# A change to a kernel

A Trainium2 kernel in raw Bass. Each change is traced through the code before it is run; then its result is given, and at the end why.

## The inputs

The reference program's inputs, by name, type and shape:

~~~text
L0_attn_a_x: float32 [32, 512, 256]
L0_attn_a_Wc_down: float32 [256, 128]
L0_attn_a_Wq_up: float32 [128, 256]
L0_attn_a_Wkv_up: float32 [128, 32]
L0_attn_a_Wc_proj: float32 [256, 256]
L0_attn_b_Wq: float32 [256, 256]
L0_attn_b_Wk: float32 [256, 256]
L0_attn_b_Wv: float32 [256, 256]
L0_attn_b_Wo: float32 [256, 256]
L0_ffn_wf: float32 [256, 256]
L0_ffn_uf: float32 [256, 256]
L0_ffn_bf: float32 [256]
L0_ffn_wi: float32 [256, 256]
L0_ffn_ui: float32 [256, 256]
L0_ffn_bi: float32 [256]
L0_ffn_wc: float32 [256, 256]
L0_ffn_uc: float32 [256, 256]
L0_ffn_bc: float32 [256]
L0_ffn_wo: float32 [256, 256]
L0_ffn_uo: float32 [256, 256]
L0_ffn_bo: float32 [256]
L0_ffn_in_c: float32 [256]
~~~

## The kernel

This version passes the check below. Parts that the changes do not touch are left out, as marked.

~~~python
from contextlib import ExitStack
from concourse import mybir
ALU = mybir.AluOpType
ACT = mybir.ActivationFunctionType
AX = mybir.AxisListType
F32 = mybir.dt.float32
F32R = mybir.dt.float32r
BF16 = mybir.dt.bfloat16
I32 = mybir.dt.int32
P = 128
NB = 32
T = 512
C = 256
KC = C // P
TB = T // P
H = 16
D = C // H
# ... lines 18 to 29 stand in the diff
W_KV = 14
NW = 15
# ... lines 32 to 45 stand in the diff
VW = D + 1
GW = 3 * VW + 32
LN_OPS = TB + 3 + 3 + 1 + 1 + TB
# ... lines 49 to 80 stand in the diff
UNIT_OF = {"q0": 0, "q1": 1, "kv": 2, "k0": 2, "k1": 3}
BIAS = ["b0", "b1"]
# ... lines 83 to 90 left out
for _ph in "AB":
    _all = [use for u in sorted(EVENTS[_ph]) for use in EVENTS[_ph][u]]
    STRETCHES += [(_ph + "pro0", 1, EARLY[_ph] + LATE[_ph]), (_ph + "pro1", 1, EARLY[_ph] + MAX0),
                  (_ph + "first", 1, [use for use in _all if use not in LAST]),
                  (_ph + "body", NB - 1, _all),
                  (_ph + "last", 1, LAST), (_ph + "bias", 1, BIAS)]
STRETCHES.append(("C", NB // XC, OUTC))
ROUNDS = {"E": (NB + 2, 0), "L": (NB + 1, 0), "A": (NB, 0), "M": (NB, UH), "V": (NB, 3)}
# ... lines 99 to 108 stand in the diff
    "c_sum": ("A", 6, 6), "c_new": ("A", 1, 1), "c_low": ("A", 1, 1),
    "max_full": ("M", UA, UA), "max_taken": ("M", UA, UA),
}
def freed(u, buffers):
    return u - buffers + 1 if u >= buffers else max(v for v in range(UA) if v % buffers == u) + 1 - UA
# ... lines 114 to 119 left out
class Pass:
    def __init__(self, name):
        self.name = name
        self.shared = name == "A"
        self.split = SPLIT[name]
        self.first = steps(name, *LAST, "move3")
        self.all = steps(name)
    def round(self, use, b):
        if use in LAST:
            return b - 1
        if use in EARLY[self.name]:
            return b + 2
        return b if use in ["y0", "y1", "y2", "move3"] + MAX1 else b + 1
    def val(self, sem, n, k):
        kind, ra, rb = RATES[sem]
        rounds, more = ROUNDS[kind]
# ... lines 136 to 139 left out
class Work:
    def __init__(self, key, it=0):
        self.order, self.start, self.base, self.it = ORDER[key] + (it,)
    def slot(self, use):
        return (self.start + self.order.index(use)) % 2
    def count(self, slot, k):
        return self.it * (len(self.order) // 2) + (self.base[slot] + k)
    def nth(self, use):
        return self.order.index(use) // 2
# ... lines 149 to 156 left out
def build(nc, x, wts, cols, bo_rows, out):
    ctx = ExitStack()
    with ctx:
        def sb(name, shape, dt=F32):
            return ctx.enter_context(nc.sbuf_tensor(name, shape, dt))
        def sem(name):
# ... lines 163 to 169 stand in the diff
        wh = sb("wh", [P, W_COLS], F32R)
        wl = sb("wl", [P, W_COLS], F32R)
        x_in = sb("x_in", [P, TB, C])
        x_res = sb("x_res", [P, TB, C])
        xn = sb("xn", [P, TB, C])
        xT_h = sb("xT_h", [P, KC, T], F32R)
# ... lines 176 to 185 stand in the diff
        y_raw = sb("y_raw", [P, 2, T])
        tok = sb("tok", [P, TB, C])
        tT_h = sb("tT_h", [P, KC, T], F32R)
        tT_l = sb("tT_l", [P, KC, T], F32R)
        x_new = sb("x_new", [P, TB, C])
        gate = sb("gate", [P, 3, KC, T])
        cell = sb("cell", [P, KC, T])
        c_h = sb("c_h", [P, KC, T], F32R)
        c_l = sb("c_l", [P, KC, T], F32R)
# ... lines 195 to 201 stand in the diff
        power = sb("power", [P, TB])
        ident = sb("ident", [P, P])
        ident_b = sb("ident_b", [P, P], BF16)
        neg_mask = sb("neg_mask", [P, P], BF16)
        tick = sb("tick", [1, 1 + P_BUFS])
        col = sb("col", [P, 8])
        bo_sb = sb("bo_sb", [P, C])
        ps_exp = ctx.enter_context(nc.psum_tensor("ps_exp", [P, EXP_BANKS, 512], F32))
        ps_max = ctx.enter_context(nc.psum_tensor("ps_max", [P, MAX_BANKS, 512], F32))
        ps_y = ctx.enter_context(nc.psum_tensor("ps_y", [P, 512], F32))
        ps_w = ctx.enter_context(nc.psum_tensor("ps_w", [P, 2, 512], F32))
        S = {name: sem(name) for name in RATES}
        work_full = [sem(f"work_full{i}") for i in range(2)]
        work_free = [sem(f"work_free{i}") for i in range(2)]
        zeroed, consts, ident_cast = sem("zeroed"), sem("consts"), sem("ident_cast")
        w_raw = [sem(f"w_raw{i}") for i in range(6)]
        w_high, w_low = sem("w_high"), sem("w_low")
        small_loaded, col_half = sem("small_loaded"), sem("col_half")
        c_start = sem("c_start")
        c_loaded = [sem(f"c_loaded{i}") for i in range(XC)]
        ln_c = sem("ln_c")
        high_c, tanh_c, sum_c = sem("high_c"), sem("tanh_c"), sem("sum_c")
        out_stored = [sem(f"out_stored{i}") for i in range(XC)]
# ... lines 225 to 231 stand in the diff
        block = ctx.enter_context(nc.Block())
        def wait(eng, ph, name, n, k):
            value = ph.val(name, n, k)
            if isinstance(value, int) and value <= 0:
                return
            eng.wait_ge(S[name], value)
        def wait_full(eng, w, use):
            eng.wait_ge(work_full[w.slot(use)], w.count(w.slot(use), w.nth(use) + 1))
        def wait_read(eng, w, *uses, bank_of=None):
            need = {}
            for use in uses:
                if bank_of and w.order.index(use) > w.order.index(bank_of):
                    need = {slot: max(need.get(slot, 0), 0) for slot in range(2)}
                    continue
                need[w.slot(use)] = max(need.get(w.slot(use), 0), w.nth(use) + 1)
            if bank_of:
                need[w.slot(bank_of)] = max(need.get(w.slot(bank_of), 0), w.nth(bank_of))
            for slot, k in need.items():
                value = w.count(slot, k)
# ... lines 251 to 259 stand in the diff
        def _(sp):
            sp.dma_start(col[:, :], cols).then_inc(small_loaded, 16)
            sp.dma_start(bo_sb[:, :], bo_rows).then_inc(small_loaded, 16)
            for i in range(NW):
                if i >= 6:
                    sp.wait_ge(w_low, i - 5)
                sp.dma_start(gate[:, (i % 6) // 2, i % 2, :], wts[i]).then_inc(w_raw[i % 6], 16)
            def load(ph, b):
                sp.dma_start(x_in[:, :, :], (x_v if ph.shared else x1_v)[b]).then_inc(S["x_loaded"], 16)
            def load_residual(ph, b):
                if not ph.shared:
                    wait(sp, ph, "x2_stored", b, 16)
                sp.dma_start(x_res[:, :, :], (x_v if ph.shared else x1_v)[b]).then_inc(S["xres_loaded"], 16)
# ... lines 273 to 302 stand in the diff
            def attention(ph, b, w, first=False, last=False):
                wait(sp, ph, "ln_x", b + 1, LN_OPS)
                if not ph.shared:
# ... lines 306 to 308 left out
                wait(sp, ph, "scores_full", b, 0)
                stack_half(ph, b, 1)
# ... lines 311 to 318 stand in the diff
                if not ph.shared and not last:
                    store_x2(ph, b + 2)
                max_rows(ph, b + 1, 0, w, MAX0)
            for ph in (pass_a, pass_b):
# ... lines 323 to 325 left out
                for n in range(2):
                    load(ph, n)
                    if not ph.shared:
# ... lines 329 to 336 stand in the diff
                            wait(sp, ph, "ln_x2", 0, LN_OPS)
                            wait(sp, ph, "x2_stored", 0, 16)
                max_rows(ph, 0, 0, Work(ph.name + "pro1"), MAX0)
                attention(ph, 0, Work(ph.name + "first"), first=True)
# ... lines 341 to 345 left out
            wait(sp, pass_b, "x_stored", NB - 1, 16)
            wait(sp, pass_b, "ln_x2", NB + 1, LN_OPS)
            wait(sp, pass_b, "ln_a", NB - 1, LN_OPS)
            wait(sp, pass_b, "y_copied", NB - 1, 4)
            wait_read(sp, Work("Bbias"), *BIAS)
            for i in range(XC):
                sp.dma_start(x_c[i], x3_v[i]).then_inc(c_loaded[i], 16)
            def store_c(t, last=False):
                for i in range(XC):
                    sp.wait_ge(sum_c, 2 * XC * t + (2 * i + 2))
                    sp.dma_start(out_v[XC * t + i], x_c[i]).then_inc(out_stored[i], 16)
                    if not last:
                        sp.wait_ge(out_stored[i], 16 * t + 16)
                        sp.dma_start(x_c[i], x3_v[XC * t + (XC + i)]).then_inc(c_loaded[i], 16)
            with sp.Fori(0, NB // XC - 1) as t:
                store_c(t)
            store_c(NB // XC - 1, last=True)
# ... lines 363 to 371 stand in the diff
            pool.memset(ident[:, :], 0.0).then_inc(zeroed, 1)
            pool.memset(neg_mask[:, :], 0.0).then_inc(zeroed, 1)
            pool.memset(tick[:, :], 0.0)
# ... lines 375 to 395 stand in the diff
                wait(pool, ph, "exp_done", t, u + 1)
                at = 1 + u % P_BUFS
                pool.tensor_tensor(tick[:, at:at + 1], tick[:, 0:1], tick[:, 0:1], ALU.mult)
                pr = probs[:, u % P_BUFS, 0:n * width].rearrange("p (h n) -> p h n", h=n)[:, :, 0:P]
# ... lines 400 to 407 left out
            def attention(ph, b, table):
                for u in range(UA):
                    mask(ph, b, u)
# ... lines 411 to 425 stand in the diff
                with pool.Fori(0, NB - 1) as t:
                    attention(ph, t + 1, ph.all)
                rstd_of(ph, NB - 1, "post")
# ... lines 429 to 442 left out
        def _(act):
            act.wait_ge(small_loaded, 32)
            act.activation(col[:, 0:4], col[:, 0:4], ACT.Copy, scale=0.5).then_inc(col_half, 1)
            act.activation(col[:, 6:8], col[:, 6:8], ACT.Copy, scale=2.0).then_inc(col_half, 1)
            act.wait_ge(col_half, 2)
            def copy_high(ph, w, use, dst, name):
                wait_full(act, w, use)
                act.activation(dst, ps_w[:, w.slot(use), :], ACT.Copy).then_inc(S[name], 1)
            def first_part(ph, n, w, use):
                unit = UNIT_OF[use]
                wait(act, ph, f"written{unit % 2}", n, 0)
                wait_full(act, w, use)
                if use == "kv":
# ... lines 456 to 465 stand in the diff
                    wait(act, ph, "v_moved", n, 0)
                wait_full(act, w, use)
                bank = ps_w[:, w.slot(use), :]
                if ph.shared:
                    src, dst = bank[:, 0:2 * P].rearrange("p (b n) -> p b n", b=2)[:, :, D:2 * D], \
                        v_next[:, 2 * i:2 * i + 2, 0, :]
                else:
                    src, dst = bank, v_next[:, 2 * i:2 * i + 2, :, :].rearrange("p b h d -> p (b h d)")
                ins = act.activation(dst, src, ACT.Copy)
# ... lines 475 to 481 stand in the diff
            def exps(ph, t, u):
                heads, _, width = EXP_UNITS[u % NU]
                used = len(heads) * width
                wait(act, ph, "pv_done", t, quads_freed(u, P_BUFS))
                wait(act, ph, "scores_full", t, u + 1)
                act.activation(probs[:, u % P_BUFS, 0:used], ps_exp[:, u % EXP_BANKS, 0:used], ACT.Exp)\
                    .then_inc(S["exp_done"], 1)
            def copy_y(ph, t, g):
                wait(act, ph, "pv_done", t, NQ * (g + 1))
                act.activation(y_raw[:, g % 2, :], ps_y[:, :], ACT.Copy).then_inc(S["y_copied"], 1)
            def gates(ph, n, w, use):
                m, g = divmod(int(use[1]), 3)
                wait_full(act, w, use)
                act.activation(gate[:, g, m, :], ps_w[:, w.slot(use), :], ACT.Tanh,
                               bias=col[:, 2 * g + m:2 * g + m + 1], scale=0.5 if g < 2 else 1.0)\
                    .then_inc(work_free[w.slot(use)], 1)
            def step(ph, b, w, use):
# ... lines 499 to 505 left out
                elif use == "lat":
                    copy_high(ph, w, use, lat_h[:, :], "high_l")
                elif use[1] == "T":
                    copy_high(ph, w, use, tT_h[:, int(use[-1]), :], "high_a")
                elif use[0] == "h":
# ... lines 511 to 518 stand in the diff
                    values(ph, n, w, use)
                elif use[0] == "m":
                    max_high(ph, n, w, use)
                elif use[0] == "g":
# ... lines 523 to 560 left out
        def _(dve):
            for i in range(NW):
                dve.wait_ge(w_raw[i % 6], 16 * (i // 6 + 1))
                raw = gate[:, (i % 6) // 2, i % 2, :]
                cut = slice(512 * i, min(512 * i + 512, W_COLS))
                raw = raw[:, 0:cut.stop - cut.start]
# ... lines 567 to 573 stand in the diff
            def first_state(n):
                done = 4 * n
                dve.memset(cell[:, :, :], 0.0).then_inc(c_start, 1)
# ... lines 577 to 586 left out
            def token_sums(src, s, first=0, end=TB):
                for b in range(first, end):
                    dve.bn_stats(stats[:, b, :], src[:, b, :]).then_inc(s, 1)
# ... lines 590 to 603 left out
            def norm_apply(src, dst, s, count):
                mean, y = ln_t[:, 3, :], ln_t[:, 2, :]
                dve.wait_ge(s, count(TB + 8))
                for b in range(TB):
                    dve.tensor_scalar(dst[:, b, :], src[:, b, :], mean[:, b:b + 1], y[:, b:b + 1],
                                      ALU.subtract, ALU.mult).then_inc(s, 1)
            def low(ph, w, use, dst, high, name, n, k):
                wait(dve, ph, name, n, k)
                dve.tensor_tensor(dst, ps_w[:, w.slot(use), :], high.bitcast(F32), ALU.subtract)\
                    .then_inc(work_free[w.slot(use)], 1)
            def take_max(ph, n, half, u):
                heads, qb, width = MAX_UNITS[u % NU]
                h0 = 8 * half + 4 * (u // NU) + heads[0]
                k = len(heads)
                wait(dve, ph, "max_full", n, half * UH + u + 1)
                dve.tensor_reduce(neg_max[:, qb, h0:h0 + k],
                                  ps_max[:, u % MAX_BANKS, 0:k * width].rearrange("p (h n) -> p h n", h=k),
                                  AX.X, ALU.max, negate=True).then_inc(S["max_taken"], 1)
            def max_low(ph, n, w, use):
# ... lines 623 to 629 stand in the diff
                norm_sums(S["ln_x"], lambda k: ph.val("ln_x", n, k))
            def add_bias(ph, n, w, use, first):
                i = int(use[1])
                if i == 0 and not first:
                    wait(dve, ph, "x_stored", n - 2, 0)
                wait_full(dve, w, use)
                dve.tensor_tensor(x_new[:, 2 * i:2 * i + 2, :].rearrange("p b c -> p (b c)"),
                                  ps_w[:, w.slot(use), :],
                                  c_bias[:, 2 * i:2 * i + 2, :].rearrange("p b c -> p (b c)"), ALU.add)\
                    .then_inc(work_free[w.slot(use)], 1)
            def ln_x2(ph, n):
# ... lines 641 to 646 left out
                token_sums(x_in, S["ln_x2"])
                norm_sums(S["ln_x2"], lambda k: ph.val("ln_x2", n, k))
# ... lines 649 to 657 stand in the diff
                if g == 0:
                    wait_read(dve, w, "v0", "v1")
                wait(dve, ph, "pv_done", n, NQ * (g + 1) - NQ * GROUPS)
                heads = 1 if ph.shared else 4
                src = v_next[:, :, 0:1, :] if ph.shared else v_next[:, :, 4 * g:4 * g + heads, :]
                dve.tensor_copy(v_heads[g][:, :, 0:heads, 0:D], src).then_inc(S["v_moved"], 1)
            def normalise(ph, t, w, g):
                use = f"y{g}"
                wait_full(dve, w, use)
                bank = ps_w[:, w.slot(use), :].rearrange("p (b j d) -> p b j d", b=TB, j=4)
                dve.reciprocal(inv[:, g % 2, :, :], bank[:, :, :, D]).then_inc(S["inv_sum"], 1)
                wait(dve, ph, "inv_sum", t, g + 1)
                dve.tensor_tensor(tok[:, :, 64 * g:64 * g + 64].rearrange("p b (j d) -> p b j d", d=D),
                                  bank[:, :, :, 0:D], inv[:, g % 2, :, :].unsqueeze(3).to_broadcast([P, TB, 4, D]),
                                  ALU.mult).then_inc(work_free[w.slot(use)], 1)
            def post(ph, n, w):
# ... lines 674 to 746 left out
            for ph in (pass_a, pass_b):
# ... lines 748 to 766 left out
                for i in range(2):
                    use = BIAS[i]
                    wait_full(dve, w, use)
                    for b in range(2):
                        ins = dve.tensor_tensor(c_bias[:, 2 * i + b, :], ps_w[:, w.slot(use), b * C:(b + 1) * C],
# ... lines 772 to 782 left out
            def out_c(t, w, last=False):
                for i in range(XC):
                    for k in range(KC):
                        use = f"cT{i}{k}"
                        dve.wait_ge(high_c, 2 * XC * t + (2 * i + k + 1))
                        dve.tensor_tensor(turned_c[i % 2][1][:, k, :], ps_w[:, w.slot(use), :],
                                          turned_c[i % 2][0][:, k, :].bitcast(F32), ALU.subtract)\
                            .then_inc(work_free[w.slot(use)], 1)
                    if not (last and i == XC - 1):
                        norm_ahead(t, i + 1)
                    for half in range(2):
                        use = f"ch{i}{half}"
                        wait_full(dve, w, use)
                        dve.tensor_tensor(h_c[i][:, 2 * half:2 * half + 2, :],
                                          ps_w[:, w.slot(use), :].rearrange("p (b c) -> p b c", c=C),
                                          c_bias[:, 2 * half:2 * half + 2, :], ALU.add)\
                            .then_inc(work_free[w.slot(use)], 1)
            norm_ahead(0, 0)
            with dve.Fori(0, NB // XC - 1) as t:
                out_c(t, Work("C", t))
# ... lines 803 to 809 stand in the diff
                n = 3 * len(terms)
                i = 0
                for lh, ll, rh, rl in terms:
                    for a, b in ((lh, rh), (lh, rl), (ll, rh)):
                        ins = pe.matmul(dst, a, b, start=first and i == 0, stop=last and i == n - 1)
# ... lines 815 to 819 left out
            def filled(ins, w, use):
                ins.then_inc(work_full[w.slot(use)], 1)
            def turn(w, use, src, k, *made):
                bank = claim(w, use, *made)
                for b in range(TB):
                    ins = pe.transpose(bank[:, b * P:(b + 1) * P], src[:, b, k * P:(k + 1) * P], ident[:, :])
                filled(ins, w, use)
            def by_token(w, use, i, hi, lo, tile, *made):
                bank = claim(w, use, *made)
                for b in range(2):
                    blk = slice((2 * i + b) * P, (2 * i + b + 1) * P)
                    ins = exact(bank[:, b * C:(b + 1) * C],
# ... lines 832 to 838 left out
            def parts_of_x(ph, n, w, use):
                if ph.shared:
# ... lines 841 to 843 left out
                    if use == "lat":
                        bank = claim(w, use, *made)
                        ins = exact(bank, [(wh[:, cut + k * P:cut + (k + 1) * P], wl[:, cut + k * P:cut + (k + 1) * P],
                                            xT_h[:, k, :], xT_l[:, k, :]) for k in range(KC)])
                    else:
                        bank = claim(w, use, *made)
                        ins = exact(bank, [(wh[:, cut:cut + P], wl[:, cut:cut + P],
                                            lat_h[:, :], lat_l[:, :])])
                else:
                    bank = claim(w, use, "x2T0", "x2T1")
                    ins = by_width(w, use, int(use[1]), W_BQ if use[0] == "q" else W_BK, xT_h, xT_l, bank)
                filled(ins, w, use)
            def values(ph, n, w, use):
                i = int(use[1])
                if ph.shared:
                    wait(pe, ph, "kv_copied", n, 1)
                    bank = claim(w, use)
                    for b in range(2):
                        blk = slice((2 * i + b) * P, (2 * i + b + 1) * P)
                        ins = pe.transpose(bank[:, b * P:(b + 1) * P], kv_sb[:, blk], ident[:, :])
                    filled(ins, w, use)
# ... lines 865 to 881 stand in the diff
                bank = claim(w, use)
                for b in range(2):
                    ins = pe.transpose(bank[0:8, b * P:(b + 1) * P],
# ... lines 885 to 902 stand in the diff
                g, q = u // NU, QUAD_END[u % NU]
# ... lines 904 to 907 left out
                for unit in QUADS[q]:
                    heads, kb, width = EXP_UNITS[unit]
                    at = (g * NU + unit) % P_BUFS
                    for i, j in enumerate(heads):
                        v = 0 if ph.shared else VW * j
                        ins = pe.matmul(ps_y[32 * j:32 * j + 32, T - width:T], v_sb[:, kb, g, v:v + 32],
                                        probs[:, at, i * width:(i + 1) * width],
                                        start=(kb == 0), stop=(kb == TB - 1))
                ins.then_inc(S["pv_done"], 1)
            def turn_y(ph, t, w, g):
                use = f"y{g}"
                wait(pe, ph, "y_copied", t, g + 1)
                bank = claim(w, use)
                for b in range(TB):
                    ins = pe.transpose(bank[:, b * P:(b + 1) * P], y_raw[:, g % 2, b * P:(b + 1) * P], ident[:, :])
# ... lines 923 to 1009 left out
    def get(name):
        return np.asarray(inputs["L0_" + name])
# ... lines 1012 to 1018 left out
    for at, name in ((W_F, "ffn_wf"), (U_F, "ffn_uf"), (W_I, "ffn_wi"), (U_I, "ffn_ui"), (W_G, "ffn_wc"),
                     (U_G, "ffn_uc"), (W_O, "ffn_wo"), (U_O, "ffn_uo"), (W_BQ, "attn_b_Wq"), (W_BK, "attn_b_Wk"),
                     (W_BV, "attn_b_Wv"), (W_BO, "attn_b_Wo")):
# ... lines 1022 to 1037 left out
~~~

## The check

Each version is built for the chip and then run in the instruction-level simulator with its race detector on. The run must end, and the outputs must be finite and agree with the reference within bounds. A version can fail by a data race, a semaphore race, a deadlock, NaN or inf, wrong values, a read of memory that it has not written, or a refusal by the build. The simulator fills memory that was never written with NaN and refuses most reads of bytes that still belong to an earlier tile.

## Change 1, to the kernel above

~~~diff
--- before.py
+++ after.py
@@ -18,12 +18,12 @@
 SCALE = 0.25
 EPS = 1e-5
 NEG = -1e30
-Q_PARTS = (0, 1, 2, 0, 1, 0)
-K_PARTS = (2, 1, 0, 1, 0, 0)
-Q_RUNS = ((0, 0, 3), (3, 0, 2), (5, 0, 1))
-K_RUNS = ((0, 0, 3), (3, 1, 2), (5, 2, 1))
-ROWS = D * len(Q_PARTS)
+Q_RUNS = ((0, 0, 1), (1, 0, 2))
+K_RUNS = ((0, 0, 2), (2, 0, 1))
+ROWS = D * 3
 STACK = ROWS + 2
+SIDE = P // 2
+SIDES = (0, 1)
 W_DOWN_Q, W_PROJ = 0, 1
 W_F, U_F, W_I, U_I, W_G, U_G, W_O, U_O = range(2, 10)
 W_BQ, W_BK, W_BV, W_BO = range(10, 14)
@@ -32,14 +32,14 @@
 W_COLS = (NW - 1) * 512 + P
 GATES = ((W_F, U_F), (W_I, U_I), (W_G, U_G))
 EXP_UNITS = [((j,), 0, 512) for j in range(4)] + [((j,), 1, 384) for j in range(4)] + \
-            [((0, 1), 2, 256), ((2, 3), 2, 256), ((0, 1, 2, 3), 3, 128)]
+            [((0, 2), 2, 256), ((1, 3), 2, 256), ((0, 2), 3, 128), ((1, 3), 3, 128)]
 MAX_UNITS = [((j,), 3, 512) for j in range(4)] + [((j,), 2, 384) for j in range(4)] + \
-            [((0, 1), 1, 256), ((2, 3), 1, 256), ((0, 1, 2, 3), 0, 128)]
+            [((0, 2), 1, 256), ((1, 3), 1, 256), ((0, 2), 0, 128), ((1, 3), 0, 128)]
 NU = len(EXP_UNITS)
 UA = 4 * NU
 UH = 2 * NU
 EXP_BANKS, MAX_BANKS, P_BUFS, PV_LAG = 3, 2, 8, 3
-QUADS = [(0, 1, 2, 3), (4, 5, 6, 7), (8, 9), (10,)]
+QUADS = [(0, 1, 2, 3), (4, 5, 6, 7), (8, 9), (10, 11)]
 NQ = len(QUADS)
 GROUPS = 4
 QUAD_END = {units[-1]: q for q, units in enumerate(QUADS)}
@@ -49,32 +49,31 @@
 LN_COUNT = {"lnx": "ln_x", "ln2": "ln_x2", "post": "ln_a"}
 MAX0, MAX1 = ["m00", "m01"], ["m10", "m11"]
 EVENTS = {
-    "A": {0: ["lat"], 2: ["q0"], 4: ["q0+", "y3", "move3"], 5: ["kv"], 6: ["kv+", "yT0", "yT1"],
-          8: ["o0", "o1", "post"], 9: ["v0"], 10: ["v1"], 11: ["q1"], 12: ["q1+", "post+"], 13: ["sT0", "sT1"],
-          16: ["g0-", "g0", "y0"], 18: ["move0"], 19: MAX1, 20: ["g1-", "g1", "lnx"], 23: ["g2-"],
-          24: ["g2", "lnx+", "y1"], 26: ["move1"], 29: ["g3-", "g3", "c0"], 31: ["g4-", "g4"],
-          35: ["g5-", "g5"], 36: ["y2", "move2"], 38: MAX0, 39: ["xT0", "xT1"], 41: ["c1", "state"]},
-    "B": {0: ["x2T0", "x2T1"], 2: ["q0"], 4: ["q0+", "y3", "move3", "k0"], 6: ["k0+", "yT0"], 7: ["yT1", "q1"],
-          8: ["q1+", "o0", "o1", "post"], 9: ["v0"], 10: ["v1"], 13: ["post+", "k1"],
-          14: ["k1+", "sT0", "sT1"], 16: ["g0-"], 17: ["y0", "move0", "g0"], 19: MAX1, 20: ["g1-"],
-          21: ["g1", "lnx"], 23: ["g2-"], 24: ["g2", "lnx+"], 25: ["xT0", "xT1"], 26: ["y1", "move1"],
-          27: ["h0", "h1"], 28: ["c0"], 29: ["g3-", "ln2"], 30: ["g3"], 31: ["g4-", "g4", "ln2+"],
-          37: ["y2", "move2"], 38: MAX0, 39: ["g5-", "g5"], 41: ["c1"], 42: ["state"]},
+    "A": {0: ["lat"], 2: ["q0"], 4: ["y3", "move3"], 5: ["kv"], 7: ["yT0", "yT1"], 9: ["o0", "o1", "post"],
+          10: ["v0"], 11: ["v1"], 12: ["q1"], 13: ["post+"], 14: ["sT0", "sT1"], 17: ["g0-", "g0", "y0"],
+          20: ["move0"], 21: [*MAX1], 22: ["g1-", "g1", "lnx"], 25: ["g2-"], 26: ["g2", "lnx+", "y1"], 28: ["move1"],
+          32: ["g3-", "g3", "c0"], 34: ["g4-", "g4"], 38: ["g5-", "g5"], 39: ["y2", "move2"], 41: [*MAX0],
+          43: ["xT0", "xT1"], 45: ["c1", "state"]},
+    "B": {0: ["x2T0", "x2T1"], 2: ["q0"], 4: ["y3", "move3", "k0"], 7: ["yT0"], 8: ["yT1", "q1"],
+          9: ["o0", "o1", "post"], 10: ["v0"], 11: ["v1"], 14: ["post+", "k1"], 15: ["sT0", "sT1"], 17: ["g0-"],
+          19: ["y0", "move0", "g0"], 21: [*MAX1], 22: ["g1-"], 23: ["g1", "lnx"], 25: ["g2-"], 26: ["g2", "lnx+"],
+          27: ["xT0", "xT1"], 28: ["y1", "move1"], 29: ["h0", "h1"], 31: ["c0"], 32: ["g3-", "ln2"], 33: ["g3"],
+          34: ["g4-", "g4", "ln2+"], 40: ["y2", "move2"], 41: [*MAX0], 43: ["g5-", "g5"], 45: ["c1"], 46: ["state"]},
 }
 MAX_SLOTS = {
-    "A": {5: 2, 6: 3, 7: 1, 8: 2, 10: 1, 11: 1, 13: 2, 14: 3, 15: 1, 16: 2, 17: 2, 18: 2, 25: 1, 26: 1,
-          27: 2, 28: 3, 29: 2, 30: 2, 31: 2, 32: 2, 33: 2, 34: 2, 35: 2, 36: 1},
-    "B": {4: 2, 6: 2, 7: 2, 8: 2, 10: 1, 11: 1, 12: 1, 13: 1, 14: 2, 16: 1, 17: 3, 18: 4, 25: 1, 26: 2,
-          27: 2, 28: 2, 29: 2, 30: 1, 33: 1, 34: 3, 35: 3, 36: 4, 37: 1},
+    "A": {5: 1, 6: 1, 7: 1, 9: 1, 11: 1, 13: 1, 15: 1, 16: 1, 17: 1, 18: 1, 19: 1, 20: 1,
+          27: 1, 28: 1, 29: 1, 30: 1, 31: 1, 32: 1, 33: 1, 34: 1, 35: 1, 36: 1, 37: 1, 38: 1},
+    "B": {4: 1, 6: 1, 7: 1, 8: 1, 10: 1, 12: 1, 14: 1, 16: 1, 17: 1, 18: 1, 19: 1, 20: 1,
+          27: 1, 28: 1, 29: 1, 30: 1, 31: 1, 32: 1, 36: 1, 37: 1, 38: 1, 39: 2, 40: 1},
 }
 def max_units(name, slot):
-    first = sum(k for s, k in MAX_SLOTS[name].items() if s < slot)
-    return [(1, i) if i < UH else (0, i - UH) for i in range(first, first + MAX_SLOTS[name].get(slot, 0))]
+    first = sum(2 * k for s, k in MAX_SLOTS[name].items() if s < slot)
+    return [(1, i) if i < UH else (0, i - UH) for i in range(first, first + 2 * MAX_SLOTS[name].get(slot, 0))]
 LAST = ["y3", "yT0", "yT1", "o0", "o1", "post", "post+", "sT0", "sT1", "g0-", "g0", "g1-", "g1", "g2-", "g2",
         "c0", "g3-", "g3", "g4-", "g4", "g5-", "g5", "c1", "state"]
 EARLY = {"A": ["lnx", "lnx+", "xT0", "xT1"], "B": ["lnx", "lnx+", "xT0", "xT1", "h0", "h1", "ln2", "ln2+"]}
-LATE = {"A": ["lat", "q0", "q0+", "kv", "kv+", "v0", "v1", "q1", "q1+"],
-        "B": ["x2T0", "x2T1", "q0", "q0+", "k0", "k0+", "q1", "q1+", "v0", "v1", "k1", "k1+"]}
+LATE = {"A": ["lat", "q0", "kv", "v0", "v1", "q1"],
+        "B": ["x2T0", "x2T1", "q0", "k0", "q1", "v0", "v1", "k1"]}
 MOVES = ["move0", "move1", "move2", "move3"]
 NOT_ON_ACT = MOVES + ["c0", "c1", "state"] + [use + more for use in LN_COUNT for more in ("", "+")]
 SPLIT = {"A": ["q0", "kv", "q1"], "B": ["q0", "k0", "q1", "k1"]}
@@ -99,10 +98,10 @@
 RATES = {
     "x_loaded": ("E", 16, 16), "ln_x": ("E", LN_OPS, LN_OPS), "ln_x2": ("E", 0, LN_OPS),
     "high_e": ("E", 2, 2), "h_tanh": ("E", 0, 2), "x2_sum": ("E", 0, 2), "x2_stored": ("A", 0, 16),
-    "high_l": ("L", 1, 2), "part1": ("L", 3, 4), "part2": ("L", 3, 4), "part3": ("L", 3, 4),
+    "high_l": ("L", 1, 2), "part1": ("L", 3, 4),
     "kv_copied": ("L", 1, 0),
-    "written0": ("L", 96, 96), "written1": ("L", 48, 96), "stacked0": ("L", 96, 96), "stacked1": ("A", 96, 96),
-    "m_high0": ("L", 2, 2), "m_high1": ("A", 2, 2), "m_loaded0": ("L", 32, 32), "m_loaded1": ("A", 32, 32),
+    "written0": ("L", 64, 64), "written1": ("L", 32, 64), "stacked0": ("L", 128, 128), "stacked1": ("A", 128, 128),
+    "m_high0": ("L", 2, 2), "m_high1": ("A", 2, 2), "m_loaded0": ("L", 64, 64), "m_loaded1": ("A", 64, 64),
     "scores_full": ("A", UA, UA), "exp_done": ("A", UA, UA), "masked": ("A", UA, UA), "pv_done": ("A", GROUPS * NQ, GROUPS * NQ),
     "y_copied": ("A", 4, 4), "inv_sum": ("A", 4, 4), "high_a": ("A", 4, 4), "v_moved": ("V", 4, 4),
     "xres_loaded": ("A", 16, 16), "x_stored": ("A", 16, 16), "ln_a": ("A", LN_OPS, LN_OPS),
@@ -163,7 +162,7 @@
             return ctx.enter_context(nc.semaphore(name))
         x1_dram = nc.dram_tensor("x1_dram", (NB, T, C), F32, kind="Internal").ap()
         x3_dram = nc.dram_tensor("x3_dram", (NB, T, C), F32, kind="Internal").ap()
-        scratch = nc.dram_tensor("scratch", (2, 2, 3, D, 8, T), BF16, kind="Internal").ap()
+        scratch = nc.dram_tensor("scratch", (2, 2, 2, D, 8, T), F32, kind="Internal").ap()
         def tokens(a):
             return a.rearrange("b (t p) c -> b p t c", p=P)
         x_v, x1_v, x3_v, out_v = tokens(x), tokens(x1_dram), tokens(x3_dram), tokens(out)
@@ -176,10 +175,9 @@
         xT_l = sb("xT_l", [P, KC, T], F32R)
         lat_h = sb("lat_h", [P, T], F32R)
         lat_l = sb("lat_l", [P, T], F32R)
-        parts = sb("parts", [P, 4, 3, T], BF16)
-        rest = sb("rest", [P, 2, T])
-        qs = sb("qs", [P, H, T], BF16)
-        ks = sb("ks", [P, H, T], BF16)
+        parts = sb("parts", [P, 4, 2, T], F32R)
+        qs = sb("qs", [P, H // 2, T], F32R)
+        ks = sb("ks", [P, H // 2, T], F32R)
         v_next = sb("v_next", [P, TB, H, D])
         v_sb = sb("v_sb", [P, TB, GROUPS, GW])
         probs = sb("probs", [P, P_BUFS, 512])
@@ -195,7 +193,8 @@
         c_bias = sb("c_bias", [P, TB, C])
         kv_sb = c_bias[:, 0:2, :].rearrange("p b c -> p (b c)")
         neg_max = sb("neg_max", [P, TB, H])
-        m_part = [sb(f"m_part{i}", [8, 2, T // 2], BF16) for i in range(2)]
+        m_both = sb("m_both", [40, 2, T // 2], F32R)
+        m_part = [m_both[0:8, :, :], m_both[32:40, :, :]]
         inv = sb("inv", [P, 2, TB, 4])
         stats = sb("stats", [P, TB, 6])
         ln_t = sb("ln_t", [P, 6, TB])
@@ -225,7 +224,7 @@
         v_heads = [v_sb[:, :, g, 0:4 * VW].rearrange("p b (h d) -> p b h d", d=VW) for g in range(GROUPS)]
         def by_tokens(a):
             return a.rearrange("p k (a c) -> p (k a) c", c=C)
-        x_c = (x_in[:, :, :], x_res[:, :, :], by_tokens(y_raw[:, :, :]), by_tokens(rest[:, :, :]))
+        x_c = (x_in[:, :, :], x_res[:, :, :], by_tokens(y_raw[:, :, :]), by_tokens(parts[:, 0, :, :].bitcast(F32)))
         h_c = (x_new[:, :, :],) + tuple(by_tokens(gate[:, g, :, :]) for g in range(3))
         norm_c = (xn, tok)
         turned_c = ((xT_h, xT_l), (tT_h, tT_l))
@@ -251,9 +250,11 @@
                 if not (isinstance(value, int) and value == 0):
                     eng.wait_ge(work_free[slot], value)
         def part(unit, i):
-            return parts[:, unit, i if unit < 2 else 2 - i, :]
-        def k_head(ph, head):
-            return head - head % 8 if ph.shared else head
+            return parts[:, unit, i, :]
+        def rows_of(head, n):
+            return slice(SIDE * (head % 2), SIDE * (head % 2) + n)
+        def k_pair(ph, head):
+            return 4 * (head // 8) if ph.shared else head // 2
         pass_a, pass_b = Pass("A"), Pass("B")
         nc.disable_value_cache = True
         @block.sync
@@ -273,30 +274,34 @@
             def store_x2(ph, n):
                 wait(sp, ph, "x2_sum", n, 2)
                 sp.dma_start(x1_v[n], x_in[:, :, :]).then_inc(S["x2_stored"], 16)
-            def write_half(ph, n, half):
+            def write_half(ph, n, half, w):
                 wait(sp, ph, f"stacked{half}", n, 0)
                 if ph.shared and half == 0:
                     wait(sp, ph, "stacked1", n, 0)
                 for k in range(1 if ph.shared and half else 2):
-                    unit = half + 2 * k
-                    wait(sp, ph, "part3", n, 2 * half + k + 1)
+                    wait_read(sp, w, f"q{half}" if k == 0 else "kv" if ph.shared else f"k{half}")
                     heads = 1 if ph.shared and k else 8
-                    for i in range(3):
+                    for i in range(2):
                         sp.dma_start(scratch[half, k, i, :, 0:heads, :].rearrange("d g n -> g d n"),
-                                     parts[0:D * heads, unit, i, :]).then_inc(S[f"written{half}"], 16)
+                                     parts[0:D * heads, half + 2 * k, i, :].bitcast(F32)).then_inc(S[f"written{half}"], 16)
             def stack_half(ph, n, half):
-                wait(sp, ph, f"written{half}", n, 48 if ph.shared and half else 96)
+                wait(sp, ph, f"written{half}", n, 32 if ph.shared and half else 64)
                 for k, (dst, runs) in enumerate(((qs, Q_RUNS), (ks, K_RUNS))):
-                    heads = 1 if ph.shared and k else 8
-                    for at, first, blocks in runs:
-                        sp.dma_start(dst[D * at:D * (at + blocks), 8 * half:8 * half + heads, :],
-                                     scratch[0 if ph.shared and k else half, k, first:first + blocks, :, 0:heads, :]
-                                     .rearrange("j d g n -> (j d) g n")).then_inc(S[f"stacked{half}"], 16)
+                    one = ph.shared and k
+                    for side in SIDES:
+                        heads = slice(0, 1) if one else slice(side, 8, 2)
+                        pairs = slice(4 * half, 4 * half + (1 if one else 4))
+                        for at, first, blocks in runs:
+                            sp.dma_start(dst[SIDE * side + D * at:SIDE * side + D * (at + blocks), pairs, :].bitcast(F32),
+                                         scratch[0 if one else half, k, first:first + blocks, :, heads, :]
+                                         .rearrange("j d g n -> (j d) g n")).then_inc(S[f"stacked{half}"], 16)
             def max_rows(ph, n, half, w, uses):
                 wait_read(sp, w, *uses)
                 for i in range(2):
-                    sp.dma_start(qs[ROWS + i:ROWS + i + 1, 8 * half:8 * half + 8, :],
-                                 m_part[i][:, :, :]).then_inc(S[f"m_loaded{half}"], 16)
+                    for side in SIDES:
+                        at = SIDE * side + ROWS + i
+                        sp.dma_start(qs[at:at + 1, 4 * half:4 * half + 4, :].bitcast(F32),
+                                     m_part[i][side:8:2, :, :].bitcast(F32)).then_inc(S[f"m_loaded{half}"], 16)
             def store(ph, b, w):
                 wait_read(sp, w, "o0", "o1")
                 sp.dma_start((x1_v if ph.shared else x3_v)[b], x_new[:, :, :]).then_inc(S["x_stored"], 16)
@@ -311,8 +316,8 @@
                 if not first:
                     store(ph, b - 1, w)
                     load_residual(ph, b)
-                write_half(ph, b + 1, 0)
-                write_half(ph, b + 1, 1)
+                write_half(ph, b + 1, 0, w)
+                write_half(ph, b + 1, 1, w)
                 max_rows(ph, b, 1, w, MAX1)
                 wait(sp, ph, "scores_full", b, UH)
                 stack_half(ph, b + 1, 0)
@@ -329,8 +334,8 @@
                         store_x2(ph, n)
                     if n == 0:
                         load_residual(ph, 0)
-                        write_half(ph, 0, 0)
-                        write_half(ph, 0, 1)
+                        write_half(ph, 0, 0, Work(ph.name + "pro0"))
+                        write_half(ph, 0, 1, Work(ph.name + "pro0"))
                         stack_half(ph, 0, 0)
                         wait(sp, ph, "ln_x", 0, LN_OPS)
                         if not ph.shared:
@@ -363,9 +368,9 @@
             for i in range(XC):
                 sp.wait_ge(out_stored[i], 16 * (NB // XC))
             for i in range(2):
-                wait(sp, pass_b, f"written{i}", NB, 96)
-            wait(sp, pass_b, "stacked0", NB, 96)
-            wait(sp, pass_b, "m_loaded0", NB, 32)
+                wait(sp, pass_b, f"written{i}", NB, 64)
+            wait(sp, pass_b, "stacked0", NB, 128)
+            wait(sp, pass_b, "m_loaded0", NB, 64)
         nc.disable_value_cache = False
         @block.gpsimd
         def _(pool):
@@ -375,21 +380,16 @@
             pool.memset(power[:, :], -0.5)
             pool.memset(v_sb[:, :, :, :], 0.0).then_inc(zeroed, 1)
             pool.wait_ge(zeroed, 3)
-            pool.memset(ks[ROWS:P, :, :], 1.0).then_inc(consts, 1)
-            pool.wait_ge(consts, 1)
+            for side in SIDES:
+                pool.memset(ks[SIDE * side + 32:SIDE * side + SIDE, :, :].bitcast(F32), 1.0).then_inc(consts, 1)
+            pool.wait_ge(consts, 2)
             for g in range(GROUPS):
                 pool.memset(v_heads[g][:, :, :, D:D + 1], 1.0).then_inc(consts, 1)
             pool.affine_select(out=ident[:, :], in_=ident[:, :], compare_op=ALU.not_equal, fill=1.0,
                                base=0, pattern=[[-1, P]], channel_multiplier=1).then_inc(consts, 1)
             pool.affine_select(out=neg_mask[:, :], in_=neg_mask[:, :], compare_op=ALU.is_ge, fill=NEG,
                                base=0, pattern=[[-1, P]], channel_multiplier=1).then_inc(consts, 1)
-            pool.wait_ge(consts, 3 + GROUPS)
-            def third_part(ph, n, use):
-                unit, at = UNIT_OF[use], ph.split.index(use)
-                wait(pool, ph, "part2", n, at + 1)
-                wait(pool, ph, f"written{unit % 2}", n, 0)
-                pool.tensor_tensor(part(unit, 2), rest[:, at % 2, :], part(unit, 1),
-                                   ALU.subtract).then_inc(S["part3"], 1)
+            pool.wait_ge(consts, 4 + GROUPS)
             def mask(ph, t, u):
                 heads, _, width = EXP_UNITS[u % NU]
                 n = len(heads)
@@ -411,15 +411,10 @@
                     for use in table.get(u + 1, []):
                         if use[:-1] in LN_COUNT:
                             rstd_of(ph, ph.round(use, b), use[:-1])
-                    for use in table.get(u - 1, []):
-                        if use[:-1] in ph.split:
-                            third_part(ph, b + 1, use[:-1])
             for ph in (pass_a, pass_b):
                 norms = [use for use in EARLY[ph.name] if use in LN_COUNT]
                 for use in norms:
                     rstd_of(ph, 0, use)
-                for use in ph.split:
-                    third_part(ph, 0, use)
                 for use in norms:
                     rstd_of(ph, 1, use)
                 attention(ph, 0, ph.first)
@@ -456,10 +451,6 @@
                     act.activation(kv_sb, ps_w[:, w.slot(use), :], ACT.Copy).then_inc(S["kv_copied"], 1)
                 act.activation(part(unit, 0), ps_w[:, w.slot(use), :], ACT.Copy,
                                scale=SCALE if unit < 2 else 1.0).then_inc(S["part1"], 1)
-            def second_part(ph, w, use):
-                wait_read(act, w, use)
-                act.activation(part(UNIT_OF[use], 1), rest[:, ph.split.index(use) % 2, :],
-                               ACT.Copy).then_inc(S["part2"], 1)
             def values(ph, n, w, use):
                 i = int(use[1])
                 if i == 0:
@@ -475,7 +466,7 @@
                 ins.then_inc(work_free[w.slot(use)], 1)
             def max_high(ph, n, w, use):
                 half, i = int(use[1]), int(use[2])
-                wait(act, ph, f"m_loaded{1 - half}", n, 32 if half else 0)
+                wait(act, ph, f"m_loaded{1 - half}", n, 64 if half else 0)
                 wait_full(act, w, use)
                 act.activation(m_part[0][:, i, :], ps_w[0:8, w.slot(use), 0:T // 2], ACT.Copy)\
                     .then_inc(S[f"m_high{half}"], 1)
@@ -511,8 +502,6 @@
                     wait_read(act, w, use)
                     h = x_new[:, 2 * int(use[1]):2 * int(use[1]) + 2, :]
                     act.activation(h, h, ACT.Tanh).then_inc(S["h_tanh"], 1)
-                elif use[-1] == "+":
-                    second_part(ph, w, use[:-1])
                 elif use in UNIT_OF:
                     first_part(ph, n, w, use)
                 elif use[0] == "v":
@@ -567,7 +556,7 @@
                 dve.tensor_copy(wh[:, cut], raw).then_inc(w_high, 1)
                 dve.wait_ge(w_high, i + 1)
                 dve.tensor_tensor(wl[:, cut], raw, wh[:, cut].bitcast(F32), ALU.subtract).then_inc(w_low, 1)
-            dve.wait_ge(consts, 3 + GROUPS)
+            dve.wait_ge(consts, 4 + GROUPS)
             dve.tensor_copy(ident_b[:, :], ident[:, :]).then_inc(ident_cast, 1)
             dve.wait_ge(small_loaded, 32)
             dve.wait_ge(col_half, 2)
@@ -623,7 +612,7 @@
                 half, i = int(use[1]), int(use[2])
                 wait(dve, ph, f"m_high{half}", n, i + 1)
                 dve.tensor_tensor(m_part[1][:, i, :], ps_w[0:8, w.slot(use), 0:T // 2],
-                                  m_part[0][:, i, :], ALU.subtract).then_inc(work_free[w.slot(use)], 1)
+                                  m_part[0][:, i, :].bitcast(F32), ALU.subtract).then_inc(work_free[w.slot(use)], 1)
             def ln_x(ph, n):
                 wait(dve, ph, "x_loaded", n, 16)
                 token_sums(x_in, S["ln_x"])
@@ -649,9 +638,8 @@
             def split(ph, n, w, use):
                 unit, at = UNIT_OF[use], ph.split.index(use)
                 wait(dve, ph, "part1", n, at + 1)
-                wait(dve, ph, "part3", n, at - 1)
-                dve.scalar_tensor_tensor(out=rest[:, at % 2, :], in0=ps_w[:, w.slot(use), :],
-                                         scalar=SCALE if unit < 2 else 1.0, in1=part(unit, 0),
+                dve.scalar_tensor_tensor(out=part(unit, 1), in0=ps_w[:, w.slot(use), :],
+                                         scalar=SCALE if unit < 2 else 1.0, in1=part(unit, 0).bitcast(F32),
                                          op0=ALU.mult, op1=ALU.subtract)\
                     .then_inc(work_free[w.slot(use)], 1)
             def move_values(ph, n, w, g):
@@ -803,7 +791,7 @@
             out_c(NB // XC - 1, Work("C", NB // XC - 1), last=True)
         @block.tensor
         def _(pe):
-            pe.wait_ge(consts, 3 + GROUPS)
+            pe.wait_ge(consts, 4 + GROUPS)
             pe.wait_ge(ident_cast, 1)
             pe.wait_ge(w_low, NW)
             def exact(dst, terms, first=True, last=True):
@@ -865,17 +853,26 @@
                 else:
                     by_token(w, use, i, xT_h, xT_l, W_BV)
             def scores_max(ph, n, half, u):
+                if u % 2:
+                    return
                 heads, qb, width = MAX_UNITS[u % NU]
                 if u == 0:
-                    wait(pe, ph, f"stacked{half}", n, 96)
-                wait(pe, ph, "max_taken", n, half * UH + u - MAX_BANKS + 1)
-                for i, j in enumerate(heads):
-                    head = 8 * half + 4 * (u // NU) + j
-                    bank = ps_max[:, u % MAX_BANKS, i * width:(i + 1) * width]
-                    pe.matmul(bank, qs[0:ROWS, head, qb * P:(qb + 1) * P],
-                              ks[0:ROWS, k_head(ph, head), 0:width], start=True, stop=False)
-                    ins = pe.matmul(bank[:, width - P:width], ident_b[:, :], neg_mask[:, :], start=False, stop=True)
-                ins.then_inc(S["max_full"], 1)
+                    wait(pe, ph, f"stacked{half}", n, 128)
+                wait(pe, ph, "max_taken", n, half * UH + u + 2 - MAX_BANKS)
+                for i in range(len(heads)):
+                    for v in (u, u + 1):
+                        head = 8 * half + 4 * (u // NU) + MAX_UNITS[v % NU][0][i]
+                        rows = rows_of(head, ROWS)
+                        pe.matmul(ps_max[:, v % MAX_BANKS, i * width:(i + 1) * width],
+                                  qs[rows, head // 2, qb * P:(qb + 1) * P], ks[rows, k_pair(ph, head), 0:width],
+                                  start=True, stop=False)
+                    for turn_of in SIDES:
+                        for v in (u, u + 1):
+                            rows = rows_of(v + turn_of, SIDE)
+                            ins = pe.matmul(ps_max[:, v % MAX_BANKS, (i + 1) * width - P:(i + 1) * width],
+                                            ident_b[rows, :], neg_mask[rows, :], start=False, stop=turn_of == 1)
+                            if turn_of == 1 and i == len(heads) - 1:
+                                ins.then_inc(S["max_full"], 1)
             def max_turn(ph, n, w, use):
                 half, i = int(use[1]), int(use[2])
                 wait(pe, ph, "max_taken", n, half * UH + UH)
@@ -885,18 +882,23 @@
                                        neg_max[:, 2 * i + b, 8 * half:8 * half + 8], ident[:, :])
                 filled(ins, w, use)
             def scores_exp(ph, t, u):
+                if u % 2:
+                    return
                 heads, kb, width = EXP_UNITS[u % NU]
                 if u == 0:
-                    wait(pe, ph, "m_loaded0", t, 32)
+                    wait(pe, ph, "m_loaded0", t, 64)
                 if u == UH:
-                    wait(pe, ph, "m_loaded1", t, 32)
-                wait(pe, ph, "exp_done", t, freed(u, EXP_BANKS))
-                for i, j in enumerate(heads):
-                    head = 4 * (u // NU) + j
-                    ins = pe.matmul(ps_exp[:, u % EXP_BANKS, i * width:(i + 1) * width],
-                                    ks[0:STACK, k_head(ph, head), kb * P:(kb + 1) * P],
-                                    qs[0:STACK, head, T - width:T], start=True, stop=True)
-                ins.then_inc(S["scores_full"], 1)
+                    wait(pe, ph, "m_loaded1", t, 64)
+                wait(pe, ph, "exp_done", t, freed(u + 1, EXP_BANKS))
+                for i in range(len(heads)):
+                    for v in (u, u + 1):
+                        head = 4 * (u // NU) + EXP_UNITS[v % NU][0][i]
+                        rows = rows_of(head, STACK)
+                        ins = pe.matmul(ps_exp[:, v % EXP_BANKS, i * width:(i + 1) * width],
+                                        ks[rows, k_pair(ph, head), kb * P:(kb + 1) * P],
+                                        qs[rows, head // 2, T - width:T], start=True, stop=True)
+                        if i == len(heads) - 1:
+                            ins.then_inc(S["scores_full"], 1)
             def product(ph, t, u):
                 if u % NU not in QUAD_END:
                     return
~~~

### Trace

1. Hunks in order.
 - Constants: six bf16 blocks become three F32R blocks, so ROWS = 48 and STACK = 50. SIDE = 64.
 - Unit tables: two-head units become (0,2) and (1,3), and the four-head unit splits in two. NU = 12, UA = 48, UH = 24.
 - EVENTS, MAX_SLOTS, EARLY and LATE: the "+" steps of the splits go, and max slots count pairs.
 - RATES: part2 and part3 go; written, stacked and m_loaded get new counts.
 - Buffers: scratch, parts, qs, ks and m_both change shape, and rest goes. x_c[3] now sits on parts.
 - SP: write_half, stack_half and max_rows are rewritten.
 - Pool: ks memsets per side; third_part goes.
 - ACT: second_part goes, and max_high waits for 64.
 - DVE: split writes part 1 directly; max_low bitcasts.
 - PE: scores_max and scores_exp run in pairs over two row tiles.

2. Space per partition. parts grows from 12288 to 4*2*512*4 = 16384 bytes and rest frees 4096. qs was 16*512*2 = 16384 and is 8*512*4 = 16384; ks is the same. m_both is 2*256*4 = 2048 against two of 1024. The change in total is zero.

3. Stacking. Q_RUNS gives [hi, hi, lo] and K_RUNS gives [hi, lo, hi], so the product is hi*hi + hi*lo + lo*hi. Rows 48 and 49 of each side hold the two max parts in qs and 1.0 in ks. The memset covers 32:64 and 96:128, and the stack then overwrites rows 32:48. Is the memset ahead of that DMA? SP waits on `work_free` from DVE's split, and DVE ran `dve.wait_ge(consts, 4 + GROUPS)` first. The increments of consts are 2 + 4 + 1 + 1 = 8 = 4 + GROUPS. Ordered.

4. DMA counts. write_half in A: half 0 issues 2*2 DMAs = 64, half 1 issues 2 = 32; in B both halves give 64. stack_half: 2 tensors * 2 sides * 2 runs = 8 DMAs = 128. max_rows: 4 DMAs = 64. Each equals its RATES entry and its wait.

5. Does losing part3 leave a hole? write_half now waits with `wait_read` on q0, kv or k0, q1, k1. The split that frees that bank is the instruction that writes `part(unit, 1)`, and it waited for part1, ACT's write of part 0. Overwriting is held back by ACT's `written{unit % 2}` wait before part 0, which reaches DVE through part1. Both directions are covered.

6. max_rows source. `m_part[i][side:8:2, :, :]` takes partitions 1, 3, 5, 7 for side 1, shape [4,2,256], into [1,4,512]: 2048 elements each. Head 8*half + side + 2j lands in pair 4*half + j, which is head // 2. The partition step is in dim 0. The Trainium skill's DMA rule forbids stepping partitions in later dims, which this does not do.

7. scores_exp pairs. u = 0 waits freed(1,3) = 46 + 1 - 48 = -1, so unit 46 of the previous round is done, covering banks 0 and 1. u = 2 waits 1, covering bank 2 (previous 47) and bank 0 (unit 0). u = 46 waits freed(47,3) = 45, covering units 43 and 44. The two units of a pair use banks u % 3 and (u+1) % 3, so the two row tiles never share a bank at once. scores_full is incremented once per unit in order.

8. scores_max pairs. The wait is half*UH + u, so everything earlier is taken and both banks are free. Slots: A lists 12 pairs before 21 and 12 before 41; B has 12 up to 20 and 6 + 3 + 2 + 1 = 12 up to 40. Each half has its 24 units.
 The mask uses 64 rows at a time. Turn 0 adds rows of the unit's own side, turn 1 the other side's; ident_b.T @ neg_mask summed over both halves is the whole mask. Turn 1 writes bank 0 from row tile 64 after turn 0 wrote it from row tile 0. The Trainium skill's PSUM page warns that different row tiles into one bank collide. Here the turn-1 matmul of u follows the turn-0 matmul of u+1 on the same rows, of equal width 128, which started after the bank-0 one. By the TensorE page's in-order start and end, the earlier bank-0 write is over by then. Whether the race detector accepts that is not shown; this remains a possible risk only.
 Columns: the i loop is outermost, so the group of i = 0 is closed before `start=True` of i = 1 clears the bank's bits. That holds.

9. Who consumes ps_max? `take_max` stands in the printed kernel and no hunk touches it:
 `h0 = 8 * half + 4 * (u // NU) + heads[0]`, `k = len(heads)`, and
 `dve.tensor_reduce(neg_max[:, qb, h0:h0 + k], ...`.
 The destination is k adjacent heads. Do the new units still hold adjacent heads? Half 0, first group:
 - units 0-3: qb 3, heads 0, 1, 2, 3, one each: right.
 - units 4-7: qb 2, likewise.
 - unit 8, heads (0,2), qb 1: writes columns 0:2, so head 2's max goes to column 1.
 - unit 9, heads (1,3), qb 1: h0 = 1, writes columns 1:3, so head 3's max goes to column 2.
 - units 10 and 11: the same for qb 0.
 Column 3 is never written for qb 0 and 1. The second group leaves column 7, and half 1 leaves 11 and 15. The old units (0,1), (2,3) and (0,1,2,3) were adjacent, so the slice then covered all.

10. Is column 3 read? `max_turn` for i = 0 transposes `neg_max[:, 2 * i + b, 8 * half:8 * half + 8]`, that is qb 0 and 1, columns 0..7. No printed line memsets neg_max: the visible pool memsets cover ident, neg_mask, tick, power, v_sb and ks. Hidden DVE lines cannot be read here, but nothing printed points to an initial fill.
 The unwritten bytes are NaN in the simulator. If no check stops the run first, they go to m_part row 3 and, through max_rows, to qs rows 112 and 113 (side 1, rows 48 and 49) for tokens 0..255. scores_exp then multiplies them by 1.0, exp gives NaN for head 3, then probs, ps_y, tok, and the output. This happens in round 0 of pass A, in the prologue's MAX0.
 The misplaced max of head 2 alone would be mostly harmless, since the shift cancels in the softmax.

11. Remaining: x_c[3] is `parts[:, 0, :, :].bitcast(F32)`, [P,2,512] as before; its last readers are write_half DMAs, and SP's in-order wait on stacked work for round NB precedes it only indirectly through `written0` in stack_half(b + 1, 0). That closes it. The probs quads 8, 9 and 10, 11 use `enumerate(heads)` and index ps_y by j, so the products follow the new head lists.

12. Weighing. Certain on every schedule: neg_max columns 3, 7, 11 and 15 for qb 0 and 1 are read unwritten, which the simulator holds as NaN, in the first round. The row-tile question is only possible. The forecast is NaN on the way to the output; a report as a read of unwritten memory is the nearest alternative.

Verdict before the run: it produces NaN or inf (chance of passing: 4 in 100).

### Result

The version failed with a data race.

~~~text
PsumBankConflict: PSUM bank conflict (core 0): PE WRITE(ps_max) and the earlier PE WRITE(ps_max) both use PSUM bank 3, partitions 0-31, and nothing orders them: the earlier instruction is PE instruction #38 and engine PE is only synchronized with PE instructions through #27. PSUM collision: two Tensor Engine matmuls from different row tiles (stationary operands at SBUF partitions 0 and 64, tiling mode 64x128) write the same PSUM bank quadrant (partitions 0-127 and 0-127) without ordering. The PE array runs different row tiles of one tiling mode concurrently; on trn2 this is NRT error 1004 (PSUM_COLLISION) at 4 or more fp32 columns per matmul and silently wrong sums at 1-2 columns.
Prior Instruction I-5356 :  PE Matmult out=[dt.float32@ps_max_set+384:[[1024, 128], [1, 128]]] in=[dt.bfloat16@neg_mask_set:[[128, 64], [1, 128]], dt.bfloat16@ident_b_set:[[128, 64], [1, 128]]] start_tensor_calc=False stop_tensor_calc=False tile_size=(64, 128) tile_position=(0, 0) 
Current Instruction I-5358 :  PE Matmult out=[dt.float32@ps_max_set+384:[[1024, 128], [1, 128]]] in=[dt.bfloat16@neg_mask_set+8192:[[128, 64], [1, 128]], dt.bfloat16@ident_b_set+8192:[[128, 64], [1, 128]]] start_tensor_calc=False stop_tensor_calc=True tile_size=(64, 128) tile_position=(64, 0)  update:S[max_full]++1
~~~

## Trying a fix

The message names I-5356 (the earlier instruction, PE #38) and I-5358: both write ps_max+384, which is columns 384 to 511 of unit 0's bank, from tile positions (0, 0) and (64, 0). They are the bank's turn 0 and turn 1 of the new `for turn_of in SIDES:` loop. Step 8 counted on in-order completion past the row-64 matmul between them; queue order does not order different row tiles of one tiling mode, and PE is synchronized only through #27. A repair must keep each bank off a second row tile of the 64x128 mode. One 128-row mask matmul per unit does so without a new wait or table, while the score products keep their two row tiles. The same regrouping broke `take_max`, as steps 9 and 10 recount: its destination needs step 2.

~~~diff
--- before.py
+++ after.py
@@ -606,5 +606,5 @@
                 k = len(heads)
                 wait(dve, ph, "max_full", n, half * UH + u + 1)
-                dve.tensor_reduce(neg_max[:, qb, h0:h0 + k],
+                dve.tensor_reduce(neg_max[:, qb, h0:h0 + 2 * k - 1:2],
                                   ps_max[:, u % MAX_BANKS, 0:k * width].rearrange("p (h n) -> p h n", h=k),
                                   AX.X, ALU.max, negate=True).then_inc(S["max_taken"], 1)
@@ -867,11 +867,9 @@
                                   qs[rows, head // 2, qb * P:(qb + 1) * P], ks[rows, k_pair(ph, head), 0:width],
                                   start=True, stop=False)
-                    for turn_of in SIDES:
-                        for v in (u, u + 1):
-                            rows = rows_of(v + turn_of, SIDE)
-                            ins = pe.matmul(ps_max[:, v % MAX_BANKS, (i + 1) * width - P:(i + 1) * width],
-                                            ident_b[rows, :], neg_mask[rows, :], start=False, stop=turn_of == 1)
-                            if turn_of == 1 and i == len(heads) - 1:
-                                ins.then_inc(S["max_full"], 1)
+                    for v in (u, u + 1):
+                        ins = pe.matmul(ps_max[:, v % MAX_BANKS, (i + 1) * width - P:(i + 1) * width],
+                                        ident_b[:, :], neg_mask[:, :], start=False, stop=True)
+                        if i == len(heads) - 1:
+                            ins.then_inc(S["max_full"], 1)
             def max_turn(ph, n, w, use):
                 half, i = int(use[1]), int(use[2])
~~~

Each ps_max bank now sees one 64-row tile and a full-array mask; the message objects to different row tiles of one mode, so the mix should be accepted. `max_full` still rises once per unit, in order. The stepped slice fills columns h0 and h0 + 2 and ends at 16 at most, so all 16 heads are written. No space is added. The remaining risk is the mixed modes and a fault that the early stop hid. Chance of passing: 75 in 100.

The patched version passed the check.

The run confirms that the two edits together pass the check; the patched version was not run on a chip. The patch cures the fault: no ps_max bank gets writes from two row tiles of the 64x128 mode, and no wait is added. The try's "A repair must keep each bank off a second row tile" is too strict: the banks of ps_exp still take both row tiles in turn, with an `exp_done` wait between them, and the check accepts that. Its "One 128-row mask matmul per unit" holds for the one-head units; a two-head unit such as 8 to 11 issues two, one per head. It gives up a part of the change, the mask over two row tiles, while the score products keep theirs. The `take_max` hunk was not tested alone, so its NaN stays unproven by a run.

## Why change 1 failed

The deciding rule stands on the Trainium skill's PSUM page: different row tiles may not access one bank at the same time, and software must order them.

Before the change, each score matmul into `ps_max` took `qs[0:ROWS, ...]` with ROWS = 96 and each mask matmul took all 128 rows. Both start at partition 0 and are too tall for a 64-row tile, so a bank never met a second row tile and queue order was enough.

On a chip the hazard class is real (error 1004). Whether these two overlap is not run: a matmul on the later one's own row tile lies between them.

The trace in hindsight. Step 8 reached the exact pair and then excused it: "By the TensorE page's in-order start and end, the earlier bank-0 write is over by then." In-order starts and ends, with row tiles about 4 ns apart, do not by themselves show that one write is over when another tile's begins, and the check does not count the matmul between these two as an ordering. No semaphore wait stands between the turns, so the printed code was enough. Step 12 then ranked it as "only possible". Step 1 also lists EARLY among the edited tables, but the diff shows its line as unchanged context.

The fault of steps 9 and 10 is real by the code: `h0:h0 + k` with heads (0,2) and (1,3) leaves columns 3, 7, 11 and 15 without a printed writer for qb 0 and 1. Its NaN is not run, and step 12's "Certain on every schedule" went past step 10, which had left the hidden DVE lines open. It comes later anyway: the race sits in the first width-512 pair, and units 8 to 11 follow. The patched version lacks it, with `h0:h0 + 2 * k - 1:2`. Step 10's "mostly harmless" for the misplaced max was never checked against overflow or underflow.

To carry over. When matmuls use different row tiles, list for every PSUM bank and 32-partition quadrant which row tiles of that tiling mode write it, and keep each such quadrant to one of them or require a wait or an explicit drain between writes from different ones; in-order matmul starts and ends are not such an ordering.
